# A change to a kernel

A Trainium2 kernel in Tile. Each change is traced through the code before it is run; then its result is given, and at the end why.

## The inputs

The reference program's inputs, by name, type and shape:

~~~text
x: float32 [1250, 512]
src: int32 [41250]
dst: int32 [41250]
L0_gnn_W1: float32 [512, 1024]
L0_gnn_att_src1: float32 [8, 128]
L0_gnn_att_dst1: float32 [8, 128]
L0_gnn_b1: float32 [1024]
L0_gnn_W2: float32 [1024, 512]
L0_gnn_att_src2: float32 [8, 64]
L0_gnn_att_dst2: float32 [8, 64]
L0_gnn_b2: float32 [512]
L1_gnn_Wq: float32 [2, 512, 512]
L1_gnn_bq: float32 [2, 512]
L1_gnn_Wk: float32 [2, 512, 512]
L1_gnn_Wv: float32 [2, 512, 512]
L1_gnn_Wo: float32 [2, 512, 512]
L1_gnn_bo: float32 [2, 512]
L1_gnn_W1: float32 [2, 256, 512]
L1_gnn_b1: float32 [2, 256]
L1_gnn_W2: float32 [2, 512, 256]
L1_gnn_b2: float32 [2, 512]
L1_gnn_g1: float32 [2, 512]
L1_gnn_beta1: float32 [2, 512]
L1_gnn_g2: float32 [2, 512]
L1_gnn_beta2: float32 [2, 512]
L1_gnn_ln_g: float32 [512]
L1_gnn_ln_b: float32 [512]
~~~

## The kernel

This version passes the check below. Parts that the changes do not touch are left out, as marked.

~~~python
import math
from contextlib import ExitStack
import concourse.bass as bass
import concourse.tile as tile
from concourse import mybir
from concourse._compat import with_exitstack
from concourse.masks import make_identity
F32 = mybir.dt.float32
F32R = mybir.dt.float32r
BF = mybir.dt.bfloat16
FP16 = mybir.dt.float16
I32 = mybir.dt.int32
AF = mybir.ActivationFunctionType
OP = mybir.AluOpType
AX = mybir.AxisListType
PSUM = bass.MemoryType.PSUM
DRAM = bass.MemoryType.DRAM
N = 1250
P = 125
NT = 10
D = 512
E = 41250
H = 8
NCK = 323
BIG = 1e30
PCS = ((0, 512), (512, 1024), (1024, 1250))
W = 25
NW = N // W
B = 5
SL = N // B
def band(k):
    lo, hi = [], []
    for n in (k * W, (k + 1) * W):
        p = n / N
        m, sd = 33.0 * n, math.sqrt(40000.0 * p * (1 - p))
        lo.append(m - 4.0 * sd - 4)
        hi.append(m + 4.0 * sd + 4)
    return max(0, int(lo[0] // 128)), min(NCK, int(-(-hi[1] // 128)))
def dap(t, off, ap):
    return bass.AP(tensor=t.tensor, offset=t.offset + off, ap=ap)
class Engines:
# ... lines 42 to 49 stand in the diff
        def __getattr__(self, name):
            f = getattr(self.engine, name)
            def call(*a, **k):
                i = f(*a, **k)
                if self.owner.pin:
                    self.owner.tc.keep_in_program_order(i)
                return i
            return call
@with_exitstack
def gnn(ctx: ExitStack, tc: tile.TileContext, x, xT, esrc, edst, W1, W1T, A1b, b1r, W2, W2T, A2b, b2r,
        WqT, WkT, WvT, WoT, F1T, F2T, vec, lnr, out):
    nc = tc.nc
    def sb(name, side=None):
        kw = {} if side is None else {"side": side}
        return tc.tile_pool(name=name, bufs=1, reuse_waits="tile", **kw)
    def psp(name):
        return tc.tile_pool(name=name, bufs=1, space=PSUM, reuse_waits="tile")
    eng = Engines(tc)
    const = ctx.enter_context(tc.tile_pool(name="const", bufs=1))
    dram = ctx.enter_context(tc.tile_pool(name="dram", bufs=1, space=DRAM))
    Cd = dram.tile([N * N], F32, name="Cd")
    Ld = dram.tile([N * N], F32, name="Ld")
    ad = [dram.tile([16 * N], F32, name=f"ad{i}") for i in range(2)]
    x1d = dram.tile([N, D], F32, name="x1d")
    xtd = dram.tile([4, 128, N], F32, name="xtd")
    LTd = dram.tile([5, P, NT, 2 * P], F32, name="LTd")
    Dd = dram.tile([NT * P * P], F32, name="Dd")
    qkd = [[[dram.tile([128, N], F32, name=f"{n}{i}{m}") for m in range(4)] for n in ("qh", "ql", "kh", "kl")] for i in range(2)]
    eng.scalar.preload_act_table_set("natural_log_exp_and_others")
    ident = const.tile([128, 128], F32, name="ident")
    make_identity(nc, ident)
    identr = const.tile([128, 128], F32R, name="identr")
    eng.vector.tensor_copy(identr, ident)
    ones = const.tile([128, 1], F32, name="ones")
    eng.vector.memset(ones, 1.0)
    eps18 = const.tile([128, 1], F32, name="eps18")
    eng.vector.memset(eps18, 1e-18)
    eps16 = const.tile([128, 1], F32, name="eps16")
    eng.vector.memset(eps16, 1e-16)
    ones64 = const.tile([P, 64], F32, name="ones64")
    eng.vector.memset(ones64, 1.0)
    eps5 = const.tile([128, 1], F32, name="eps5")
    eng.vector.memset(eps5, 1e-5)
    big = const.tile([128, 1], F32, name="big")
    eng.vector.memset(big, BIG)
    sel = const.tile([4, 128], F32R, name="sel")
    selr = const.tile([4, 128], F32, name="selr")
    selq = const.tile([4, 128], F32, name="selq")
    nc.gpsimd.iota(selr.rearrange("p (a b) -> p a b", a=2), pattern=[[1, 2], [0, 64]], base=0,
                   channel_multiplier=-1, allow_small_or_imprecise_dtypes=True)
    eng.vector.scalar_tensor_tensor(selq, selr, 2.0, selr, op0=OP.add, op1=OP.mult)
    eng.vector.tensor_scalar(sel, selq, 0.0, None, op0=OP.is_equal)
    vecs = const.tile([128, vec.shape[1]], F32, name="vecs")
    def vcol(name, l, m):
        o = {"bq": 0, "bo": 8, "f2": 16, "g1": 24, "e1": 32, "g2": 40, "e2": 48, "f1": 56}[name]
        w = 2 if name == "f1" else 4
        return vecs[:, o + l * w + m:o + l * w + m + 1]
    def split(hi, lo, src, scale=None, part=None):
        if part != 1:
            i = eng.scalar.activation(hi, src, AF.Copy, scale=1.0 if scale is None else scale)
        if part == 0:
            return i
        if scale is None:
            return eng.vector.tensor_tensor(lo, src, hi.bitcast(F32), op=OP.subtract)
        return eng.vector.scalar_tensor_tensor(lo, src, scale, hi.bitcast(F32), op0=OP.mult, op1=OP.subtract)
    def mm3(ps, pairs, first=True, last=True):
        n = len(pairs)
        for i, (a, b) in enumerate(pairs):
            for q, (u, v) in enumerate(((0, 0), (0, 1), (1, 0))):
                eng.tensor.matmul(ps, a[u], b[v], start=first and i == 0 and q == 0,
                                 stop=last and i == n - 1 and q == 2)
    def load_w(pool, stage, dram_ap, kc, n, name, scale=None, bufs=4, aug=None):
        na = n + (0 if aug is None else aug.shape[-1])
        hi = pool.tile([128, kc, na], F32R, name=name + "_hi")
        lo = pool.tile([128, kc, na], F32R, name=name + "_lo")
        for k in range(kc):
            raw = stage.tile([128, n], F32, name=name + "_raw", tag="stage", bufs=bufs)
            nc.sync.dma_start(raw, dram_ap[k * 128:(k + 1) * 128, :])
            split(hi[:, k, 0:n], lo[:, k, 0:n], raw, scale)
            if aug is not None:
                split(hi[:, k, n:], lo[:, k, n:], aug[:, k, :])
        return hi, lo
    def rowcopy(dst, t, n):
        eng.vector.tensor_copy(dst, t[:16, :n, :P])
# ... lines 134 to 141 left out
    def bcast_row(ab, adram, h, q=nc.sync):
        q.dma_start(ab[:, h, :], dap(adram, h * N, [[0, P], [1, N]]))
    def combine(pool, raw, acc, turn, A, WT, kc, cc, dst):
# ... lines 145 to 147 left out
        def chunk(c):
            wt = raw()[:, 0:kc * 128]
# ... lines 150 to 154 left out
        def back():
            row = raw()[:16, 0:kc * 128]
# ... lines 157 to 160 left out
            eng.scalar.activation(dst, t, AF.Copy)
# ... lines 162 to 168 left out
    def counts(j):
        cr = cp.tile([P, N], F32, name="cr", bufs=2)
        nc.sync.dma_start(cr, dap(Cd, j * P * N, [[N, P], [1, N]]))
        return cr
    def neg_log(dst, src, tmp):
        eng.scalar.activation(tmp, src, AF.Ln, bias=eps18[:P])
        eng.scalar.activation(dst, src, AF.Identity, scale=-2 * BIG, bias=big[:P])
        eng.vector.scalar_tensor_tensor(dst, tmp, -1.0, dst, op0=OP.mult, op1=OP.max)
    def prep(j, cr, ln):
# ... lines 178 to 186 left out
        if lo:
            nc.sync.dma_start(dap(Ld, o, [[N, P], [1, lo]]), cr[:, 0:lo])
        if hi < N:
            nc.sync.dma_start(dap(Ld, o + hi, [[N, P], [1, N - hi]]), cr[:, hi:])
        nc.sync.dma_start(dap(Ld, o + lo, [[N, P], [1, P]]), cb[:, 1])
        nc.sync.dma_start(dap(Dd, j * P * P, [[P, P], [1, P]]), cr[:, lo:hi])
        return cr
    with sb("px", "right") as px, sb("pa") as pa, psp("pspa") as pp:
# ... lines 195 to 235 left out
        def windows(k0, k1):
            for kk in range(k0, k1):
# ... lines 238 to 243 left out
                nc.sync.dma_start(dap(Cd, 2 * kk * P * SL, [[SL, P], [P * SL, 2], [1, SL]]), ct)
        def raw_tile():
            return pa.tile([128, N], F32, name="raw", bufs=3)
        raw = raw_tile()
# ... lines 248 to 254 left out
        for k in range(4):
            raw = raw_tile()
            nc.sync.dma_start(raw, xT[k * 128:(k + 1) * 128, :])
            split(xh[:, k], xl[:, k], raw)
        W1h = px.tile([128, 4, 1040], F32R, name="W1h")
        W1l = px.tile([128, 4, 1040], F32R, name="W1l")
        for k in range(4):
            raw = raw_tile()
            nc.sync.dma_start(raw[:, 16:1040], W1[k * 128:(k + 1) * 128, :])
            eng.scalar.activation(raw[:, 0:16], A1s[:, k, :], AF.Copy)
            split(W1h[:, k], W1l[:, k], raw[:, 0:1040])
# ... lines 266 to 288 left out
        eng.vector.tensor_reduce(csr, csum, axis=AX.X, op=OP.add)
# ... lines 290 to 292 left out
        eng.vector.tensor_scalar(bad_f, cst, float(E), None, op0=OP.not_equal)
# ... lines 294 to 296 left out
        with tc.If(rv > 0):
            kw = pa.tile([128, NCK], F32, name="kw")
            eng.vector.tensor_copy(kw, key)
            with tc.For_i(0, NW, 1) as k:
                ps = pp.tile([P, SL], F32, name="fps", tag="cps", bufs=2)
                for c in range(NCK):
                    L = pa.tile([128, SL], BF, name="L", bufs=22)
# ... lines 304 to 357 left out
    def transpose_p(pp, src, dst, engines=("a", "a")):
        transposed_out(transposed(pp, src), dst, engines)
    def transposed(pp, src):
        ts = []
        for b, (i0, i1) in enumerate(((0, 8), (8, 10))):
            t = pp.tile([128, 2, 512] if b == 0 else [P, 1, 512], F32, name="ptA" if b == 0 else "ptB",
                        bufs=transpose_p.bufs[b])[:P]
            for i in range(i0, i1):
                u = i - i0
                eng.tensor.transpose(t[:, u // 4, (u % 4) * P:(u % 4 + 1) * P], src[:, i * P:(i + 1) * P], ident[:P, :P])
            ts.append((t, i0, i1))
        return ts
    def transposed_out(ts, dst, engines=("a", "a")):
        for b, (t, i0, i1) in enumerate(ts):
            n = min(4, i1 - i0)
            sv = t[:, :, 0:n * P].rearrange("p a (b c) -> p a b c", c=P)
            dv = dst(i0, i1).rearrange("p (a b) c -> p a b c", b=n)
# ... lines 375 to 380 left out
    hext2 = h2p.tile([P, NT, D], F32, name="hext2")
    acol2 = h2p.tile([P, NT, 16], F32, name="acol2")
    with sb("g1") as gp, psp("psg1") as pp:
# ... lines 384 to 386 left out
        transpose_p.bufs = (2, 1)
        st = {}
        def weights():
            b1t = st["b1t"] = gp.tile([P, 1024], F32, name="b1t")
            b2t = st["b2t"] = gp.tile([P, D], F32, name="b2t")
            nc.sync.dma_start(b1t, dap(b1r, 0, [[0, P], [1, 1024]]))
            nc.sync.dma_start(b2t, dap(b2r, 0, [[0, P], [1, D]]))
# ... lines 394 to 400 left out
            steps.append(lambda: [tc.keep_in_program_order(split(W2h[:, :, D:], W2l[:, :, D:], A2s, None, q)) for q in range(2)])
            def load(k):
                raw = gp.tile([128, 1024], F32, name="wt", bufs=2)[:, 0:D]
                nc.sync.dma_start(raw, W2[k * 128:(k + 1) * 128, :])
                split(W2h[:, k, 0:D], W2l[:, k, 0:D], raw)
            return steps + [lambda k=k: load(k) for k in range(8)]
        def proj2(j, hh, hl, hf):
# ... lines 408 to 412 left out
            e1 = min(c1, D)
            eng.vector.tensor_tensor(hext2[:, j, c0:e1], pv[:, :e1 - c0], st["b2t"][:, c0:e1], op=OP.add)
            if c1 > D:
                eng.scalar.activation(acol2[:, j, :], pv[:, D - c0:], AF.Copy)
# ... lines 417 to 441 left out
        fill = []
        def pv(n):
# ... lines 444 to 465 left out
            if h % 4 == 3:
                fill.append(lambda: hidden(j, h // 4, y))
            if h == 7:
                fill.append(lambda: proj2(j, *st["hl", j], 0))
                fill.append(lambda: proj2(j, *st.pop(("hl", j)), 1))
# ... lines 471 to 479 left out
        for n in range(U + 3):
# ... lines 481 to 485 left out
            if n == 3:
                fill.extend(weights())
            if 2 <= n < U + 2:
                tr(n - 2)
            for _ in range(2 if len(fill) > 3 else 1):
                if fill:
                    fill.pop(0)()
            if n >= 3:
                pv(n - 3)
        while fill:
            fill.pop(0)()
# ... lines 497 to 500 left out
    def rstd(pool, dst, var, n):
# ... lines 502 to 504 left out
        eng.scalar.activation(t, var, AF.Ln, bias=eps5[:np_])
        eng.scalar.activation(y, t, AF.Exp, scale=-0.5)
        eng.vector.scalar_tensor_tensor(t, var, 1e-5, y, op0=OP.add, op1=OP.mult)
        eng.vector.scalar_tensor_tensor(t, t, -0.5, y, op0=OP.mult, op1=OP.mult)
        eng.vector.scalar_tensor_tensor(dst, t, 1.5, y, op0=OP.add, op1=OP.mult)
    def stats(pool, src, dst):
        n = src.shape[-1]
        w = {512: 512, 1250: 250}[n]
        st_ = pool.tile([128, n // w, 6], F32, name="bst", bufs=2)[:src.shape[0]]
        for i in range(n // w):
            eng.vector.bn_stats(st_[:, i, :], src[:, i * w:(i + 1) * w])
        eng.vector.bn_aggr(dst, st_.rearrange("p a b -> p (a b)"))
# ... lines 517 to 542 left out
    with sb("g2") as gp, psp("psg2") as pp:
# ... lines 544 to 546 left out
        transpose_p.bufs = (2, 1)
# ... lines 548 to 551 left out
        def load_l(j):
            Lt = gp.tile([P, N], F32, name="Lt", bufs=2)
            nc.sync.dma_start(Lt, dap(Ld, j * P * N, [[N, P], [1, N]]))
            nc.sync.dma_start(Lt[:, j * P:(j + 1) * P], dap(Dd, j * P * P, [[P, P], [1, P]]))
            return Lt
        def load_d(j):
            st["Ld"] = gp.tile([P, P], F32, name="Ldg", bufs=1)
            nc.sync.dma_start(st["Ld"], dap(Ld, j * P * (N + 1), [[N, P], [1, P]]))
        def turn_l(j, i0):
            n = min(4, NT - i0)
            t = pp.tile([P, 4, P], F32, name="pt", bufs=4)[:, 0:n]
            for i in range(n):
                src = st["L"][:, (i0 + i) * P:(i0 + i + 1) * P] if i0 + i != j else st["Ld"]
                eng.tensor.transpose(t[:, i], src, ident[:P, :P])
            later(1, "a", lambda: turned_l(j, i0, t))
        def turned_l(j, i0, t):
            n = t.shape[1]
            lt = gp.tile([128, D], F32, name="raw", bufs=2)[:P, 0:n * P].rearrange("p (a b) -> p a b", b=P)
            eng.scalar.activation(lt, t, AF.Copy)
            nc.sync.dma_start(LTd[j // 2, :, i0:i0 + n, j % 2 * P:j % 2 * P + P], lt)
# ... lines 572 to 600 left out
        def pv(b):
# ... lines 602 to 610 left out
            def turn_o():
                if m == 0:
                    st["nat", j] = pp.tile([P, D], F32, name="nat", bufs=1)
# ... lines 614 to 618 left out
        def finish(j):
            y = gp.tile([P, D], F32, name="y", bufs=2)
            sc = gp.tile([P, 8], F32, name="sc", bufs=2)
            xj = gp.tile([P, D], F32, name="xj", bufs=1)
# ... lines 623 to 634 left out
            def log_sum():
                ej = gp.tile([P, D], F32, name="ej", bufs=1)
# ... lines 637 to 683 left out
        def load_w0(nm, k):
            if nm not in W0:
                W0[nm] = [w0.tile([128, 4, D], F32R, name=f"w{nm}_{p}") for p in "hl"]
            wh, wl = W0[nm]
            sc = 0.125 if nm == "q" else 1.0
            raw = gp.tile([128, D], F32, name="raw", bufs=2)
            nc.sync.dma_start(raw, (WqT if nm == "q" else WkT)[0, k * 128:(k + 1) * 128, :])
            later(1, "a", lambda: eng.scalar.activation(wh[:, k], raw, AF.Copy, scale=sc))
            later(1, "v", lambda: eng.vector.scalar_tensor_tensor(wl[:, k], raw, sc, wh[:, k].bitcast(F32),
                                                                 op0=OP.mult, op1=OP.subtract))
        def proj(nm, m, c0):
            wh, wl = W0[nm]
            c1 = c0 + 2 * P
            drain = c1 == N
            ps = pp.tile([128, 512], F32, name="pj", tag="nat" if drain and st["d"] % 3 == 2 else "pj",
                         bufs=1 if drain and st["d"] % 3 == 2 else 2)[:, :c1 - c0]
            st["d"] += 1
            mm = slice(m * 128, (m + 1) * 128)
            mm3(ps, [((wh[:, k, mm], wl[:, k, mm]), (ah[:, k, c0:c1], al[:, k, c0:c1])) for k in range(4)])
            hi, lo = qk_evac(w0, 0, nm == "q", m, c0, c1, ps)
            later(1, "a", hi)
            later(1, "v", lo)
        U = 4 * NT
        st["d"] = 0
        for k in range(8):
            at_unit.setdefault((5 + k // 2 * 4, "p"), []).append(lambda k=k: load_w0("qk"[k // 4], k % 4))
        def run(kind):
            for f in at_unit.pop((st["n"], kind), ()):
                f()
        vq = []
        def spare(all=False):
            while vq:
                vq.pop(0)()
                if not all:
                    break
        eng.pin = True
        G.prepare()
        b = 0
        while b < U or at_unit:
            st["n"] = b
            run("p")
            run("a")
            for f in at_unit.pop((b, "v*"), ()):
                vq.extend(f())
            vq.extend(at_unit.pop((b, "v"), ()))
            if b < U:
                masked(b)
                spare()
                h = 2 * (b % 4)
                st["bs", b], (s1, s2) = G.shift(b // 4, [h, h + 1], st.pop("am"))
                s1()
                mix(b, 0)
                s2()
                spare()
                mix(b, 1)
            spare(True)
            if 1 <= b < U + 1:
                tr(b - 1)
            if 2 <= b < U + 2:
                pv(b - 2)
            run("t")
            if b < U and b % 4:
                turn_l(b // 4, b % 4 * 4 - 4)
            if b < U:
                exp(b, 0)
                exp(b, 1)
            b += 1
        eng.pin = False
    h2_pool.__exit__(None, None, None)
    w0_pool.__exit__(None, None, None)
    vp = ctx.enter_context(sb("vp"))
    vt = vp.tile([P, NT, D], F32, name="vt")
    vp.tile([128, 192], F32, name="gap")
    sp = ctx.enter_context(sb("slots"))
    def slot(name):
        return sp.tile([128, 2 * N], F32R, name=name, tag="slot", bufs=4)
    K2s = []
    for i in range(2):
        t = sp.tile([128, 2, N], F32R, name=f"K2{i}")
        for hh in range(2):
            eng.vector.tensor_copy(t[0:4, hh], sel[:, 64 * hh:64 * hh + 1].to_broadcast([4, N]))
        K2s.append(t)
    def weight(dram_ap, kc, n, name, scale=None, pin=False):
        h_ = slot(name + "h")
        if kc * n > N:
            l_ = slot(name + "l")[:, 0:kc * n].rearrange("p (k n) -> p k n", k=kc)
        else:
            l_ = h_[:, N:N + kc * n].rearrange("p (k n) -> p k n", k=kc)
        h_ = h_[:, 0:kc * n].rearrange("p (k n) -> p k n", k=kc)
        w = 1024 // n
# ... lines 774 to 780 stand in the diff
                tc.keep_in_program_order(i)
        return (h_, l_), [(lambda k=k: load(k), lambda k=k: part(k, 0), lambda k=k: part(k, 1)) for k in range(0, kc, w)]
    def nothing():
        pass
    def at_once(steps):
        for step in steps:
            for f in step:
                f()
    def dense(pp, w_, xs, groups, done, after=(), add=None):
        after = list(after)
        for grp in groups:
            pss = [pp.tile([128, 512], F32, name="pf", bufs=dense.bufs) for _ in grp]
            if add is not None:
                for r in range(2):
                    for (m, c), ps in zip(grp, pss):
                        c0, c1 = PCS[c]
                        eng.tensor.matmul(ps[:, :c1 - c0], identr, add[r][:, m, c0:c1], start=(r == 0), stop=False)
            for i, (k, xh, xl) in enumerate(xs):
                for (m, c), ps in zip(grp, pss):
                    c0, c1 = PCS[c]
                    mm = slice(m * 128, (m + 1) * 128)
                    mm3(ps[:, :c1 - c0], [((w_[0][:, k, mm], w_[1][:, k, mm]), (xh[:, c0:c1], xl[:, c0:c1]))],
                        first=(i == 0 and add is None), last=(i == len(xs) - 1))
            for (m, c), ps in zip(grp, pss):
                c0, c1 = PCS[c]
                done(m, c0, c1, ps[:, :c1 - c0])
            at_once(after[:1])
            after = after[1:]
        at_once(after)
    dense.bufs = 8
    def rows(*ms):
        return [(m, c) for m in ms for c in range(3)]
    def blocks(h_, l_, pos=lambda k: k, n=4):
        return [(k, h_[:, pos(k)], l_[:, pos(k)]) for k in range(n)]
    def bnorm(pool, y, l, gn, en, m):
        mv = pool.tile([128, 2], F32, name="bmv", bufs=2)
        stats(pool, y, mv)
        rs = pool.tile([128, 2], F32, name="brs", bufs=3)
        rstd(pool, rs[:, 0:1], mv[:, 1:2], 1)
        eng.vector.tensor_tensor(rs[:, 0:1], rs[:, 0:1], vcol(gn, l, m), op=OP.mult)
        eng.vector.scalar_tensor_tensor(rs[:, 1:2], mv[:, 0:1], -1.0, rs[:, 0:1], op0=OP.mult, op1=OP.mult)
        eng.vector.tensor_tensor(rs[:, 1:2], vcol(en, l, m), rs[:, 1:2], op=OP.add)
        return rs
    def k_load(l, m):
# ... lines 825 to 831 stand in the diff
    def final_norms(fp, st1, x1s, lg):
        mv = fp.tile([P, NT, 2], F32, name="mv")
        rs = fp.tile([P, 2, NT], F32, name="rs")
        s2 = fp.tile([P, 3, NT], F32, name="s2")
        rs2 = fp.tile([P, 2, NT], F32, name="rs2")
        for j in range(NT):
            eng.vector.bn_aggr(mv[:, j], st1[:, j].rearrange("p a b -> p (a b)"))
        rstd(fp, rs[:, 0], mv[:, :, 1], NT)
        eng.vector.scalar_tensor_tensor(rs[:, 1], mv[:, :, 0], -1.0, rs[:, 0], op0=OP.mult, op1=OP.mult)
        G_ = 2
        for g in range(0, NT, G_):
            js = slice(g, g + G_)
            for j in range(g, g + G_):
                xj = x1s[j // 4][:, j % 4]
                y = vt[:, j]
                eng.scalar.activation(y, y, AF.Identity, scale=rs[:, 0, j:j + 1], bias=rs[:, 1, j:j + 1])
                eng.vector.tensor_tensor(y, y, lg, op=OP.mult)
                eng.vector.tensor_tensor_reduce(out=y, in0=y, in1=xj, scale=1.0, scalar=0.0, op0=OP.add, op1=OP.add,
                                                accum_out=s2[:, 0, j:j + 1])
            eng.vector.tensor_scalar(s2[:, 0, js], s2[:, 0, js], -1.0 / D, None, op0=OP.mult)
            for j in range(g, g + G_):
                sq = fp.tile([128, 512], F32, name="f", bufs=3)[:P]
                eng.scalar.activation(sq, vt[:, j], AF.Square, bias=s2[:, 0, j:j + 1], accum_out=s2[:, 1, j:j + 1])
            eng.vector.tensor_scalar(s2[:, 2, js], s2[:, 1, js], 1.0 / D, None, op0=OP.mult)
            rstd(fp, rs2[:, 0, js], s2[:, 2, js], G_)
            for j in range(g, g + G_):
                eng.vector.tensor_scalar(vt[:, j], vt[:, j], s2[:, 0, j:j + 1], rs2[:, 0, j:j + 1], op0=OP.add, op1=OP.mult)
                nc.sync.dma_start(out[j * P:(j + 1) * P, :], vt[:, j])
    W = {}
    W["v"], steps = weight(WvT[0], 4, 512, "wv")
    at_once(steps)
    pos = lambda k: k
    es = ExitStack()
    for l in range(2):
        with sb(f"pj{l}") as pj, psp(f"pspj{l}") as pp:
            for w_, isq in ((lambda: W["q"], True), (lambda: W["k"], False)) if l else ():
                def done(m, c0, c1, ps):
                    for f in qk_evac(pj, l, isq, m, c0, c1, ps):
                        f()
                grps = [rows(0, 1), rows(2), rows(3)] if isq else [rows(m) for m in range(4)]
                W["k" if isq else "v"], after = weight((WkT if isq else WvT)[l], 4, 512, "w", pin=True)
                dense(pp, w_(), blocks(ah, al, pos), grps, done, after)
        with sb(f"at{l}") as at, psp(f"psat{l}") as pp:
            st = {}
            fill = []
            FF = {}
            qh, ql = qkd[l][:2]
            G = 20
            def add_lb(g):
                xg = x1d[g * P:(g + 1) * P, :]
# ... lines 882 to 894 stand in the diff
                s = slice(i * P, (i + 1) * P)
                mm3(ps, [((xh[:, s], xl[:, s]), (W["v"][0][:, k, :], W["v"][1][:, k, :])) for k, xh, xl in blocks(ah, al, pos)])
                eng.scalar.activation(vt[:, i, :], ps, AF.Copy)
            def fills(n):
                m = n // 5
                if n % 5 == 1 and m < 3:
                    KS[m + 1], s1 = k_load(l, m + 1)
                    for f in s1:
                        f()
                elif n == 15:
                    FF["wo"], s1 = weight(WoT[l], 4, 512, "wo")
                    FF["w1"], s2 = weight(F1T[l], 4, 256, "w1")
                    fill.extend(s1 + s2)
            def load_q(n, two):
# ... lines 909 to 921 stand in the diff
                    st["m", n] = at.tile([P, 2, 2], F32, name="mx", bufs=2)
                q1, K1 = st["q1", n], KS[n // 5][0]
                S = pp.tile([128, N], F32, name="S", bufs=1)[:P]
                for c0, c1 in PCS:
                    eng.tensor.matmul(S[:, c0:c1], q1[:, hh, jj * P:(jj + 1) * P], K1[:, hh, c0:c1], start=True, stop=True)
                eng.vector.tensor_tensor_reduce(out=S, in0=S, in1=st["L", n, jj], scale=1.0, scalar=-1e28, op0=OP.subtract,
                                               op1=OP.max, accum_out=st["m", n][:, jj, hh:hh + 1])
            def shift(n):
                q2, mm = st["q2", n], st.pop(("mm", n))
                x = pp.tile([128, N], F32, name="S", bufs=1)[:4, 0:252]
                for jj in range(2):
                    eng.tensor.matmul(x[:, jj * 126:(jj + 1) * 126], mm[:, jj, :], identr[:P, 0:126], start=True, stop=True)
                x = x.rearrange("p (a b) -> p a b", a=2)[:, :, 0:P]
                eng.scalar.activation(q2[0:4].rearrange("p h (a b) -> p h a b", a=2), x[:, None].to_broadcast([4, 2, 2, P]),
                                      AF.Copy)
            def scores(n, k):
                q1, q2, (K1, K2) = st["q1", n], st["q2", n], KS[n // 5]
                t = pp.tile([128, 2, 512], F32, name="ST", bufs=2)[:P]
                for hh in range(2):
                    for u in range(2):
                        i = slice((2 * k + u) * P, (2 * k + u + 1) * P)
                        ps = t[:, hh, 250 * u:250 * u + 250]
                        eng.tensor.matmul(ps, K1[:, hh, i], q1[:, hh], start=True, stop=False)
                        eng.tensor.matmul(ps, K2[0:68, hh, i], q2[0:68, hh], start=False, stop=True)
                w = st["w", n, k] = at.tile([P, 2, 2, 250], F32, name="w", bufs=WB)
                wf = w.rearrange("p a b c -> p a (b c)")
                lt = st.pop(("LT", n, k)).rearrange("p a b -> p (a b)")
                eng.vector.tensor_tensor(wf, t[:, :, 0:500], lt[:, None].to_broadcast([P, 2, 500]), op=OP.subtract)
            def exps(n, k):
                w = st["w", n, k]
                eng.scalar.activation(w, w, AF.Exp)
                if k == 1:
                    st["acc"] = at.tile([P, 2, 2, 250], F32, name="acc", bufs=1)
                if k:
                    eng.gpsimd.tensor_tensor(st["acc"], st["w", n, 0] if k == 1 else st["acc"], w, op=OP.add)
                if k == 4:
                    a2 = st["a2", n] = at.tile([P, 2, 250], F32, name="a2", bufs=2)
                    eng.gpsimd.tensor_tensor(a2, st["acc"][:, :, 0], st["acc"][:, :, 1], op=OP.add)
            def pv(n, k, between):
                w = st["w", n, k]
                m = n // 5
                if k == 0:
                    st["o", n] = pp.tile([128, 2, 250], F32, name="o", bufs=1)
                for u in range(2):
                    i = 2 * k + u
                    for hh in range(2):
                        c = (2 * m + hh) * 64
                        eng.tensor.matmul(st["o", n][64 * hh:64 * hh + 64, 0], vt[:, i, c:c + 64], w[:, hh, u],
                                         start=(i == 0), stop=(i == NT - 1))
                    if u == 0 and between:
                        between()
                if k < 4:
                    return
                o, a2 = st.pop(("o", n)), st.pop(("a2", n))
                for hh in range(2):
                    eng.tensor.matmul(o[64 * hh:64 * hh + 64, 1], ones64, a2[:, hh], start=True, stop=True)
                oe = st["oe", n] = at.tile([128, 2, 250], F32, name="oe", bufs=2)
                eng.scalar.activation(oe, o, AF.Copy)
            def inverse(n):
                oe = st["oe", n]
                r = st["r", n] = at.tile([128, 250], F32, name="r", bufs=2)
                eng.scalar.activation(r, oe[:, 1], AF.Ln, bias=eps16)
                eng.scalar.activation(r, r, AF.Exp, scale=-1.0)
                eng.gpsimd.tensor_tensor(oe[:, 1], oe[:, 1], r, op=OP.mult)
            def scaled(n):
                m, g = divmod(n, 5)
                r, oe = st.pop(("r", n)), st.pop(("oe", n))
                gs = slice(250 * g, 250 * g + 250)
                def hi():
                    eng.vector.scalar_tensor_tensor(r, oe[:, 1], 2.0, r, op0=OP.subtract, op1=OP.mult)
                    eng.scalar.activation(ah[:, m, gs], r, AF.Copy, scale=-1.0)
                return [lambda: eng.vector.tensor_tensor(r, oe[:, 0], r, op=OP.mult), hi,
                        lambda: eng.vector.scalar_tensor_tensor(al[:, m, gs], r, -1.0, ah[:, m, gs].bitcast(F32),
                                                                op0=OP.mult, op1=OP.subtract)]
            def negated(n):
                if ("mm", n) not in st:
                    st["mm", n] = at.tile([P, 2, 4], F32R, name="mm", bufs=2)
                mm, mx = st["mm", n], st["m", n]
                return [lambda: eng.vector.tensor_scalar(mm[:, :, 0:2], mx, -1.0, None, op0=OP.mult),
                        lambda: eng.vector.scalar_tensor_tensor(mm[:, :, 2:4], mx, -1.0, mm[:, :, 0:2].bitcast(F32),
                                                                op0=OP.mult, op1=OP.subtract)]
            eng.pin = True
            KS = {}
            KS[0], steps = k_load(l, 0)
            for f in steps:
                f()
            if l:
                fill.extend(add_lb(g) for g in range(NT))
            due = {}
            LTB, WB, LAG = 5, 5, 3
            load_q(0, False)
            load_q(0, True)
            load_q(1, False)
            load_row(0, 0)
            load_row(0, 1)
            for k in range(LTB - 1):
                load_col(0, k)
            T = 5 * G
            for t in range(-8, T + 5):
                n, k = divmod(t, 5)
                if k == 0 and 0 <= n < G - 2:
                    load_q(n + 2, False)
                if k == 0 and 0 <= n < G - 1:
                    load_q(n + 1, True)
                if k in (1, 3) and -1 <= n < G - 2:
                    load_row(n + 2, k // 2)
                if 0 <= t < T - LTB + 1:
                    load_col(*divmod(t + LTB - 1, 5))
                if k == 0 and 0 <= n < G:
                    fills(n)
                if fill:
                    load, due[t + 2, "a"], due[t + 3, "v"] = fill.pop(0)
                    load()
                small = []
                if k == 3 and 2 <= n <= G:
                    small = scaled(n - 2)
                if k == 3 and -1 <= n < G - 1:
                    small[0:0] = negated(n + 1)[:1]
                    small[2:2] = negated(n + 1)[1:]
                for f in small[:4]:
                    f()
                if k != 3 and 0 <= n + 1 + (k == 4) < G and t > -7:
                    largest(n + 1 + (k == 4), (k + 1) % 5)
                if 0 <= t < T:
                    scores(n, k)
                due.pop((t, "v"), nothing)()
                for f in small[4:]:
                    f()
                if t < 2:
                    values(t + 8)
                if LAG <= t < T + LAG:
                    pv(*divmod(t - LAG, 5), (lambda: shift(n + 1)) if k == 3 and n < G - 1 else None)
                elif k == 3 and -1 <= n < G - 1:
                    shift(n + 1)
                if 0 <= t < T:
                    exps(n, k)
                due.pop((t, "a"), nothing)()
                if k == 3 and 1 <= n <= G:
                    inverse(n - 1)
            for f in scaled(G - 1):
                f()
            eng.pin = False
        xtp = (es if l == 0 else ctx).enter_context(sb(f"xt{l}"))
        with sb(f"ff{l}") as fp, psp(f"psff{l}") as pp:
            dense.bufs = 6 if l else 8
            xt = xtp.tile([128, 4, N], F32, name="xt")
            for m in range(4):
                nc.sync.dma_start(xt[:, m], xtd[m])
            bh = fp.tile([128, 4, N], F32R, name="bh")
            bl = fp.tile([128, 4, N], F32R, name="bl")
            w2, steps = weight(F2T[l], 2, 512, "w2")
            at_once(steps)
            if l == 0:
                W["q"], steps = weight(WqT[1], 4, 512, "wq", 0.125)
                at_once(steps)
            pend, late = [], []
            pin = tc.keep_in_program_order
            def stage1(bn, gn, en, norm):
                def done(m, c0, c1, ps):
                    while late and c0 == 0:
                        late.pop(0)()
                    if norm is norm2:
                        eng.scalar.activation(xt[:, m, c0:c1], ps, AF.Identity, bias=vcol(bn, l, m))
                    else:
                        eng.vector.scalar_tensor_tensor(xt[:, m, c0:c1], ps, vcol(bn, l, m), xt[:, m, c0:c1], op0=OP.add, op1=OP.add)
                    if c1 == N:
                        fin = norm(*pend.pop(0)) if pend else None
                        pend.append((m, bnorm(fp, xt[:, m], l, gn, en, m)))
                        if fin:
                            fin()
                return done
            def flush(norm):
                while pend:
                    norm(*pend.pop(0))()
                while late:
                    late.pop(0)()
            def norm1(m, rs):
                pin(eng.scalar.activation(bh[:, m], xt[:, m], AF.Identity, scale=rs[:, 0:1], bias=rs[:, 1:2]))
                pin(eng.scalar.activation(xt[:, m], xt[:, m], AF.Identity, scale=rs[:, 0:1], bias=rs[:, 1:2]))
                return lambda: pin(eng.vector.tensor_tensor(bl[:, m], xt[:, m], bh[:, m].bitcast(F32), op=OP.subtract))
            def norm2(m, rs):
                q = second(m)
                if l == 0:
                    pin(eng.scalar.activation(ah[:, q], xt[:, m], AF.Identity, scale=rs[:, 0:1], bias=rs[:, 1:2]))
                pin(eng.scalar.activation(xt[:, m], xt[:, m], AF.Identity, scale=rs[:, 0:1], bias=rs[:, 1:2]))
                def fin():
                    if l == 0:
                        pin(eng.vector.tensor_tensor(al[:, q], xt[:, m], ah[:, q].bitcast(F32), op=OP.subtract))
                        nc.sync.dma_start(xtd[m], xt[:, m])
                    else:
                        late.append(lambda: turn_back(m))
                return fin
            st1 = fp.tile([P, NT, 4, 6], F32, name="st1") if l else None
            def turn_back(m):
# ... lines 1116 to 1130 left out
            if l:
                lg = fp.tile([P, D], F32, name="lg")
                nc.sync.dma_start(lg, dap(lnr, 0, [[0, P], [1, D]]))
                x1s = [t[:P, 2:4].rearrange("p a b -> p (a b)")[:, 0:4 * D].bitcast(F32) for t in (ah, al)]
                x1s = [t.rearrange("p (a b) -> p a b", a=4) for t in x1s]
                x1s.append(sp.tile([128, 1024], F32, name="raw", bufs=3)[:P].rearrange("p (a b) -> p a b", a=2))
# ... lines 1137 to 1146 left out
def _layout(i):
# ... lines 1148 to 1152 left out
    for n in ("src", "dst"):
# ... lines 1154 to 1167 left out
    r["lnr"] = c(np.stack([i["L1_gnn_ln_g"], i["L1_gnn_ln_b"]]))
    return r
_ORDER = ["x", "xT", "esrc", "edst", "W1", "W1T", "A1b", "b1r", "W2", "W2T", "A2b", "b2r",
          "WqT", "WkT", "WvT", "WoT", "F1T", "F2T", "vec", "lnr"]
def _build(arrays):
# ... lines 1173 to 1177 left out
    args.append(nc.dram_tensor("out_0_dram", (N, D), mybir.dt.from_np(np.dtype("float32")),
# ... lines 1179 to 1188 left out
~~~

## The check

Each version is built for the chip and then run in the instruction-level simulator with its race detector on. The run must end, and the outputs must be finite and agree with the reference within bounds. A version can fail by a data race, a semaphore race, a deadlock, NaN or inf, wrong values, a read of memory that it has not written, or a refusal by the build. The simulator fills memory that was never written with NaN and refuses most reads of bytes that still belong to an earlier tile. Tile gives a tile its slot at its first write; tiles of one tag take their slots in the order in which the code first writes them, while other ready work may be reordered; a deadlock over slots is found when the kernel is built.

## Change 1, to the kernel above

~~~diff
--- before.py
+++ after.py
@@ -42,8 +42,8 @@
     def __init__(self, tc):
         self.tc = tc
         self.pin = False
-        self.vector, self.scalar, self.tensor, self.gpsimd = (
-            self.Queue(self, e) for e in (tc.nc.vector, tc.nc.scalar, tc.nc.tensor, tc.nc.gpsimd))
+        self.vector, self.scalar, self.tensor, self.gpsimd, self.sync = (
+            self.Queue(self, e) for e in (tc.nc.vector, tc.nc.scalar, tc.nc.tensor, tc.nc.gpsimd, tc.nc.sync))
     class Queue:
         def __init__(self, owner, engine):
             self.owner, self.engine = owner, engine
@@ -774,7 +774,7 @@
         raws = {}
         def load(k):
             raw = raws[k] = sp.tile([128, 1024], F32, name="raw", bufs=3).rearrange("p (k n) -> p k n", k=w)
-            nc.sync.dma_start(raw, dram_ap[k * 128:(k + w) * 128, :].rearrange("(k p) n -> p k n", p=128))
+            eng.sync.dma_start(raw, dram_ap[k * 128:(k + w) * 128, :].rearrange("(k p) n -> p k n", p=128))
         def part(k, q):
             i = split(h_[:, k:k + w], l_[:, k:k + w], raws[k], scale, q)
             if pin:
@@ -825,7 +825,7 @@
         _, _, kh, kl = qkd[l]
         K1, K2 = slot("K1").rearrange("p (a b) -> p a b", a=2), K2s[m % 2]
         def put(dst, src):
-            return lambda: nc.sync.dma_start(dst.bitcast(F32), src[m].rearrange("(h p) s -> p h s", h=2))
+            return lambda: eng.sync.dma_start(dst.bitcast(F32), src[m].rearrange("(h p) s -> p h s", h=2))
         return (K1, K2), [put(K1[0:64], kh), put(K1[64:128], kh), put(K2[4:68], kl)]
     def second(m):
         return (m + 2) % 4
@@ -882,13 +882,13 @@
                 ts = []
                 def load():
                     t = sp.tile([128, 1024], F32, name="raw", bufs=3)[:P].rearrange("p (a b) -> p a b", a=2)
-                    nc.sync.dma_start(t[:, 0], xg)
-                    nc.sync.dma_start(t[:, 1], dap(lnr, D, [[0, P], [1, D]]))
+                    eng.sync.dma_start(t[:, 0], xg)
+                    eng.sync.dma_start(t[:, 1], dap(lnr, D, [[0, P], [1, D]]))
                     ts.append(t)
                 def work():
                     t = ts.pop()
                     eng.vector.tensor_tensor(t[:, 0], t[:, 0], t[:, 1], op=OP.add)
-                    nc.sync.dma_start(xg, t[:, 0])
+                    eng.sync.dma_start(xg, t[:, 0])
                 return load, nothing, work
             def values(i):
                 ps = pp.tile([128, 2, 512], F32, name="ST", bufs=2)[:P, 0]
@@ -909,13 +909,13 @@
                 m, g = divmod(n, 5)
                 q = st["q2" if two else "q1", n] = at.tile([128, 2, 250], F32R, name="q2" if two else "q1", bufs=2 if two else 3)
                 for dst, src in ((q[4:68], qh),) if two else ((q[0:64], qh), (q[64:128], ql)):
-                    nc.sync.dma_start(dst.bitcast(F32), src[m][:, 250 * g:250 * g + 250].rearrange("(h p) t -> p h t", h=2))
+                    eng.sync.dma_start(dst.bitcast(F32), src[m][:, 250 * g:250 * g + 250].rearrange("(h p) t -> p h t", h=2))
             def load_row(n, jj):
                 t = st["L", n, jj] = at.tile([P, N], F32, name="lr", bufs=2)
-                nc.sync.dma_start(t, dap(Ld, (2 * (n % 5) + jj) * P * N, [[N, P], [1, N]]))
+                eng.sync.dma_start(t, dap(Ld, (2 * (n % 5) + jj) * P * N, [[N, P], [1, N]]))
             def load_col(n, k):
                 t = st["LT", n, k] = at.tile([P, 2, 250], F32, name="lt", bufs=LTB)
-                nc.sync.dma_start(t, LTd[n % 5, :, 2 * k:2 * k + 2])
+                eng.sync.dma_start(t, LTd[n % 5, :, 2 * k:2 * k + 2])
             def largest(n, k):
                 jj, hh = divmod(k, 2)
                 if k == 0:
~~~

### Trace

1. The diff, hunk by hunk.
 - Engines: adds `sync` as a wrapped queue, so `eng.sync.dma_start` calls `keep_in_program_order` when `eng.pin` is true.
 - `weight.load`: the load into `raw` (pool `sp`, tag `raw`, 3 bufs, [128, 1024] F32) goes through `eng.sync`.
 - `k_load.put`: three loads into a `slot` tile (K1, 4 bufs) and into `K2s[m % 2]`.
 - `add_lb`: two loads into a `raw` tile, and the store `xg <- t[:, 0]` to `x1d`.
 - `load_q`: tags `q1` (3 bufs) and `q2` (2 bufs). `load_row`: tag `lr` (2 bufs). `load_col`: tag `lt` (5 bufs).
 No shape, size, address or buffer count changes.

2. Where the pin is active. `eng.pin` is true in the attention block from `eng.pin = True` before `KS = {}` to `eng.pin = False` after `scaled(G - 1)`. The weight loads through `at_once(steps)` in `ff` and in `pj` run unpinned, apart from `pin=True` splits, which use `tc.keep_in_program_order(i)` on the split only. Those loads behave as before. The changed behaviour lies in the loop `for t in range(-8, T + 5)`, with T = 100, and its prologue. The issuing engine is the same SP queue, and Tile still makes the waits, so no data access loses its dependency. The question for each tag is this: does a pinned DMA need a slot that is freed only by something pinned behind it on the same queue?

3. Tag `lr`. `load_row(n + 2, k // 2)` runs at k = 1 and 3. The readers are `largest(n + 1 + (k == 4), (k + 1) % 5)`. L[0,0] is read at t = -6 and t = -5; `load_row(1, 0)` comes at t = -4. L[0,1] is read at t = -4 and -3; `load_row(1, 1)` comes at t = -2. Middle trip: L[n+1,0] is last read at (n, 0), and its slot is wanted at (n, 1). L[n+1,1] is last read at (n, 2) and wanted at (n, 3). The last loads are those of n + 2 = 19. Every release precedes the load in program order, so this tag closes.

4. Tags `q1` and `q2`. At (n, 0), `load_q(n + 2, False)` takes the slot of q1[n-1], last read in `scores(n-1, 4)` one trip earlier. At t = 0 only q1[0] and q1[1] exist, so the third slot is free. `load_q(n + 1, True)` takes the slot of q2[n-1], last read in the same `scores(n-1, 4)`. `shift(n + 1)` writes q2[0:4] at (n, 3), after the DMA of that tile; for n + 1 = 0 that is t = -2, and the DMA was in the prologue. Nothing waits backwards.

5. Tag `lt`. The prologue loads columns 0 to 3; trip t loads column t + 4. At t = 0 that takes the fifth slot. At t = 1 column 5 takes the slot of column 0, read in `scores(0, 0)` at t = 0. At t = 95 column 99 takes that of column 94, read at t = 94. Fine.

6. `k_load`. `fills` calls it at n = 1, 6, 11, for m + 1 = 1, 2, 3. `slot` has four buffers: wv takes two (4 * 512 = 2048 > 1250), and K1(0) and K1(1) take the others. K1(2) at n = 6 (t = 30) takes a slot of wv, last read by `values(9)` at t = 1. K2s[0] is rewritten at n = 6, after its last reader at n = 4. At n = 15, `wo` takes two slots and `w1` one, with K1(3) live; K1(2) was last read at n = 14. No wait points at a later DMA.

7. Tag `raw` under `weight.load` at n = 15. The loop does `load, due[t + 2, "a"], due[t + 3, "v"] = fill.pop(0)`, then `load()`, and only later in the same trip `due.pop((t, "v"), nothing)()`. With one load per trip, the fourth load wants the first tile's slot while the first tile's `part(k, 1)` is still ahead in program order. Does that block? The remaining reader is a VectorE instruction. It needs its own raw, loaded earlier, and `hi` from ScalarE at t + 2. The vector work ahead of it (`largest`, `scores`) needs rows and columns loaded in earlier trips, before `load()`. If order is held per queue, the DMA waits for VectorE and VectorE needs nothing later from SP. This closes on that reading.

8. Tag `raw` under `add_lb`, layer l = 1: `fill.extend(add_lb(g) for g in range(NT))` puts ten entries in, popped from t = -8.
 - t = -8: load(0), raw tile A; work due at t = -5.
 - t = -7: load(1), tile B; work due at -4.
 - t = -6: load(2), tile C; work due at -3. Three buffers are now held.
 - t = -5: load(3) comes first, its DMA being the first write of tile D. After it comes `due.pop((-5, "v"))()`, which is work(0): `eng.vector.tensor_tensor(t[:, 0], ...)`, then `eng.sync.dma_start(xg, t[:, 0])`.
 Tile D needs a slot. B and C are released even later, so A is the earliest to become free. The last reader of A is the store DMA of work(0).

9. Can the store run before load(3)? Previously both were `nc.sync` instructions without the pin, so the store, once ready, could be placed ahead of the stalled load. Now both pass through `eng.sync` with `eng.pin` true, and both are kept in program order on SP: load(3), then store(0). Load(3) waits for A's release, the release waits for store(0) to finish, and store(0) stands behind load(3). The Trainium skill page "DMA: Bandwidth & Descriptors" says that a DMA's semaphore wait takes place on the issuing sequencer before dispatch, so a waiting load also holds what follows it on SP. The cycle closes, and `bufs=3` gives no spare slot.

10. Could an earlier event save it? `work` has no earlier call: the "a" entry is `nothing`, and `ts.pop()` happens only at due v. Older `raw` tiles from weight loads can only occupy slots, never add one. Layer 0 has no `add_lb`, but the build traces both layers.

11. Weighing. The tags `lr`, `q1`, `q2`, `lt` and `slot` hold, and `raw` with weights holds. The `add_lb` loads at distance three over three buffers, with the freeing store on the same pinned queue, form a cycle on every schedule. The forecast is a deadlock over slots, found when the kernel is built, at load(3) of layer 1, before any value or race matters.

Verdict before the run: it deadlocks (chance of passing: 4 in 100).

### Result

The version deadlocked.

~~~text
DeadlockException: Deadlock detected!
Tile raw_16443 (needed by I-16444, InstDMACopy from kernel.py::53) is waiting for a slot of tag 'raw' (without tag= or offset=, a tile's tag is its name) of pool 'slots' (bufs=3); all of that tag's slots are held by raw_16386, raw_16403, raw_16420.
Tile S_16580 (needed by I-16581, InstMatmult from kernel.py::53) is waiting for a slot of tag 'S' (without tag= or offset=, a tile's tag is its name) of pool 'psat1' (bufs=1); all of that tag's slots are held by S_16549.
If the tiles on a line above must be live at the same time, raise bufs= for their tag or give some of them another tag.
  line 1186, in kernel: nc = _build(arrays)
  line 1180, in _build: with tile.TileContext(nc) as tc:
~~~

## Trying a fix

Steps 8 and 9 found it: raw_16443 is load(3), the holders raw_16386, raw_16403 and raw_16420 are loads 0 to 2, and S_16580 and S_16549 in psat1 are a consequence. Each freeing store must precede the third following load; the empty "a" entry offers that place.

~~~diff
--- before.py
+++ after.py
@@ -890,5 +890,5 @@
                     eng.vector.tensor_tensor(t[:, 0], t[:, 0], t[:, 1], op=OP.add)
                     eng.sync.dma_start(xg, t[:, 0])
-                return load, nothing, work
+                return load, work, nothing
             def values(i):
                 ps = pp.tile([128, 2, 512], F32, name="ST", bufs=2)[:P, 0]
~~~

work(g) now runs at the end of trip t + 2, so store(0) is queued at t = -6 and load(3) at t = -5 waits only on something ahead of it. At most three raw tiles are live, and every DMA stays pinned. The addition moves earlier on VectorE, where it needs only a load two trips old. The pinned weight loads at n = 15 have no freeing store on SP. What remains is a hidden race or another stall in layer 1. Chance of passing: 86 in 100.

The patched version passed the check.

The pass confirms that `work(g)` two trips after its load closes the slot cycle with each changed DMA still on `eng.sync`; the patched version was not run on a chip. The patch cures the fault. It gives up one trip between a load and its addition in `add_lb`, and moves that addition and its store to the end of trip t + 2. The pass does not show that each converted DMA is sound when pinned alone.

## Why change 1 failed

The rule comes from the code and the result: in pinned order on one queue, the store that frees a slot must not stand behind the load that needs it. Before the change the copies on SP were unpinned, so a ready store could be placed ahead of a load that still waited for its slot.

On a chip. The build stops while the instructions are being ordered, so no program exists and nothing reaches a chip.

The trace in hindsight. The forecast was right, by the real cause. Steps 8 and 9 decided it.

Step 7 is false in "the fourth load wants the first tile's slot". At n = 15, `wo` gives two steps (w = 2) and `w1` one (w = 4), so there are three loads, at t = 75, 76 and 77, for three buffers.

Steps 7 and 9 rested on a reading of `keep_in_program_order`, whose body is not printed; the results agree with it for SP. The patched version keeps the pinned SP queue, so the closings for `lr`, `q1`, `q2`, `lt` and `slot` agree with its pass.

To carry over. When DMA loads and stores of one tag are pinned to program order on one queue, count the tiles whose loads stand before the store that frees the first tile, including a tile loaded earlier in the same trip. If that count is greater than `bufs`, and none of those tiles becomes free before the first one, the order deadlocks.
